# A change to a kernel

A Trainium2 kernel in raw Bass. Each change is traced through the code before it is run; then its result is given, and at the end why.

## The inputs

From the reference program:

~~~python
kernel_name = 'mk_seq_preln_d1_jaxref_r8_e2c8a8'
~~~

The reference program's inputs, by name, type and shape:

~~~text
L0_attn_x: float32 [8, 256, 128]
L0_attn_Wqkv: float32 [3072, 128]
L0_attn_bqkv: float32 [3072]
L0_attn_Wout: float32 [128, 1024]
L0_attn_bout: float32 [128]
L0_attn_rel_k_emb: float32 [129, 64]
L0_attn_rel_v_emb: float32 [129, 64]
L0_attn_alphas_raw: float32 [3, 16]
L0_ffn_base_w: float32 [128, 128]
L0_ffn_base_b: float32 [128]
L0_ffn_lora_A: float32 [128, 8]
L0_ffn_lora_B: float32 [8, 8, 128]
L0_ffn_router_w: float32 [8, 128]
L0_ffn_router_b: float32 [8]
~~~

## The kernel

This version passes the check below. Parts that the changes do not touch are left out, as marked.

~~~python
import numpy as np
import concourse.bass as bass
from concourse import mybir
from contextlib import ExitStack
def preln_attention_ffn(nc: bass.Bass, x_d, wqkv_d, bqkv_d, wout_d, bout_d, relk_d, relv_d, relvc_d, alphas_d,
                        wffn_d, bffn_d, lorab_d, out_d):
    f32, bf16 = mybir.dt.float32, mybir.dt.bfloat16
    ALU, ACT = mybir.AluOpType, mybir.ActivationFunctionType
    AX = mybir.AxisListType
    B, N, DIM = x_d.shape
    P = 128
    VOCAB, DH = relv_d.shape
    MAXREL = (VOCAB - 1) // 2
    NP = wqkv_d.shape[1] // (3 * P)
    ORDER = alphas_d.shape[1] // NP
    TOPK = 32
    ROUNDS = TOPK // 8
    SCALE = DH ** -0.5
    E_ = 8
    R_ = lorab_d.shape[0] // E_
    SCALING = 16 / R_
    EPS = 1e-5
    T = N // P
    TILES = B * T
    PAIRS = B * NP
    HEADS = 2 * PAIRS
    LOW = -3.0e38
    STEEP = 2.0 ** 64
    WIN = 192
    FILL = MAXREL - 1
    DYN = P + FILL
    ROW = 2 * DYN + P
    LEFT = MAXREL
    AROW = 2 * WIN + 2 * MAXREL
    REST = E_ + R_
    FFN = DIM + REST
    DRING = 4
    band_d = [nc.dram_tensor(f"band_scratch{i}", (P, 2 * ROW), f32).ap() for i in range(2)]
    diag_d = [nc.dram_tensor(f"diag_scratch{i}", (P, AROW), f32).ap() for i in range(DRING)]
    ctx = ExitStack()
    with ctx:
        def sb(name, shape, dt=f32):
            return ctx.enter_context(nc.sbuf_tensor(name, shape, dt))
        def sem(name):
            return ctx.enter_context(nc.semaphore(name))
        ident = sb("ident", [P, P])
# ... lines 47 to 95 left out
        y_sb, yn, ynT, o_sb = x_sb, xn, xnT, xn
        ffn = sb("ffn", [P, TILES, FFN])
        warm = sb("warm", [P, 1])
# ... lines 99 to 109 left out
        def pb(name):
            return ctx.enter_context(nc.psum_tensor(name, [P, 512], f32))
        ps_qk, ps_p0, ps_p1, ps_s0, ps_s1, ps_a, ps_d, ps_y = (
            pb(n) for n in ("ps_qk", "ps_p0", "ps_p1", "ps_s0", "ps_s1", "ps_a", "ps_d", "ps_y"))
        ps_p, ps_s = [ps_p0, ps_p1], [ps_s0, ps_s1]
        ps_v, ps_r1, ps_r2, ps_r3, ps_rows = ps_qk, ps_d, ps_p1, ps_p0, ps_d
# ... lines 116 to 128 left out
        skew_in = [sem(f"skew_in{i}") for i in range(4)]
        s_ready, s_saved, s_added = sem("s_ready"), sem("s_saved"), sem("s_added")
        top_step, nmax_done = sem("top_step"), sem("nmax_done")
        limit_done, ramp_done, pen_added = sem("limit_done"), sem("ramp_done"), sem("pen_added")
# ... lines 133 to 135 left out
        t_ready, t_saved = sem("t_ready"), sem("t_saved")
        g_ready, g_saved, clipped = sem("g_ready"), sem("g_saved"), sem("clipped")
        v_ready, v_saved = sem("v_ready"), sem("v_saved")
        r1_ready, r2_ready, r3_ready = sem("r1_ready"), sem("r2_ready"), sem("r3_ready")
        r1_saved, r2_saved, r3_saved = sem("r1_saved"), sem("r2_saved"), sem("r3_saved")
        rows_ready, rows_saved = sem("rows_ready"), sem("rows_saved")
        proj_done, yp_saved, y_done, var2_done = sem("proj_done"), sem("yp_saved"), sem("y_done"), sem("var2_done")
        rstd2_done, shift_done, yn_done = sem("rstd2_done"), sem("shift_done"), sem("yn_done")
        ynT_ready, ynT_saved, layer_ready, layer_saved = (
            sem(n) for n in ("ynT_ready", "ynT_saved", "layer_ready", "layer_saved"))
        last_root, last_yn, last_ynT, last_f = sem("last_root"), sem("last_yn"), sem("last_ynT"), sem("last_f")
        f_ready, f_saved, last_f_saved = sem("f_ready"), sem("f_saved"), sem("last_f_saved")
        lmax_done, gate_exp = sem("lmax_done"), sem("gate_exp")
        z_done, zT_ready, zT_saved = sem("z_done"), sem("zT_ready"), sem("zT_saved")
        l_ready, o_done = sem("l_ready"), sem("o_done")
        by_done, warmed = sem("by_done"), sem("warmed")
        out_sent = sem("out_sent")
        block = ctx.enter_context(nc.Block())
        def on(p):
            return 0 <= p < PAIRS
        def past(p):
            return min(p + 1, PAIRS)
        def reach(eng, semaphore, value):
            if value > 0:
                eng.wait_ge(semaphore, value)
        def ring(eng, semaphores, i):
            if i >= 0:
                eng.wait_ge(semaphores[i % len(semaphores)], 16 * (i // len(semaphores) + 1))
        SLOTS = range(-3, PAIRS + 4)
        MADE = 1 + 1 + 1 + 4 + 1 + 1 + 1 + 1 + 1
        INSIDE = B - 2
        DONE = TILES - T
        GROUPS = TILES // 4
        @block.sync
        def _(sp):
# ... lines 171 to 194 left out
            def load_ffn():
                for dst, src in ((wffn[:], wffn_d), (bffn[:, 0:DIM + E_], bffn_d.to_broadcast([P, DIM + E_])),
                                 (lorab[0:E_ * R_, :], lorab_d), (lorab[E_ * R_:P, :], lorab_d)):
                    sp.dma_start(dst, src).then_inc(ffn_in, 16)
            def send_a(g):
                sp.wait_ge(normed, T * (g + 1))
                if g < DRING:
                    sp.wait_ge(scratch_zero, 16 * (2 + DRING))
                ring(sp, diag_in, g - DRING)
                src = bass.AP(a_sb[g % 3][:].tensor, 0, [[T * N, P], [N + MAXREL, T], [1, WIN]])
                dst = bass.AP(diag_d[g % DRING].tensor, LEFT, [[AROW, P], [WIN, T], [1, WIN]])
                sp.dma_start(dst, src).then_inc(diag_out[g % DRING], 16)
            def fetch_diagonals(g):
                p = g // 2
                ring(sp, diag_out, g)
                reach(sp, g_ready, p - 1)
                src = bass.AP(diag_d[g % DRING].tensor, 0, [[AROW + 1, P], [LEFT + WIN + 1, T], [1, P]])
                sp.dma_start(diag[p % 2][:, g % 2, :, :], src).then_inc(diag_in[g % DRING], 16)
            def slot(q):
                if on(q + 1):
                    p = q + 1
                    reach(sp, s_added, 2 * (p - 1))
                    for h in range(2):
                        ring(sp, band_out, 2 * p + h)
                        src = bass.AP(band_d[p % 2].tensor, h * ROW + P - 1, [[2 * ROW - 1, P], [DYN, T], [1, WIN]])
                        sp.dma_start(skew[p % 2][:, h, :, :], src).then_inc(skew_in[(2 * p + h) % 4], 16)
                if on(q - 1):
                    send_a(2 * q - 2)
                    fetch_diagonals(2 * q - 2)
                if on(q + 2):
                    p = q + 2
                    for h in range(2):
                        sp.wait_ge(band_filled, p + 1)
                        ring(sp, skew_in, 2 * p + h - 4)
                        dst = bass.AP(band_d[p % 2].tensor, h * ROW, [[2 * ROW, P], [DYN + P, T], [1, DYN]])
                        sp.dma_start(dst, band[p % 2][:, h, :].rearrange("p (t c) -> p t c", t=T)
                                     ).then_inc(band_out[(2 * p + h) % 4], 16)
                if on(q - 1):
                    send_a(2 * q - 1)
                    fetch_diagonals(2 * q - 1)
            for q in SLOTS:
                slot(q)
# ... lines 237 to 245 left out
        def _(pool):
            nc.gpsimd.memset(ones[:], 1.0).then_inc(made, 1)
            nc.gpsimd.memset(zeros[:], 0.0).then_inc(made, 1)
            pool.wait_ge(made, 2)
            nc.gpsimd.affine_select(out=ident[:], in_=ones[:], compare_op=ALU.is_equal, fill=0.0, base=0,
                                    pattern=[[-1, P]], channel_multiplier=1).then_inc(made, 1)
            for h in range(2):
# ... lines 253 to 258 left out
            nc.gpsimd.memset(bffn[:, DIM + E_:FFN], 0.0).then_inc(made, 1)
            nc.gpsimd.memset(warm[:], 1.0).then_inc(made, 1)
            nc.gpsimd.memset(halves[:], -0.5).then_inc(made, 1)
            nc.gpsimd.memset(eps[:], EPS).then_inc(made, 1)
            def add_skew(g):
                p = g // 2
                ring(pool, skew_in, g)
                pool.wait_ge(s_saved, g + 1)
                near = bass.AP(s_sb[g % 4][:].tensor, 0, [[T * N, P], [N + MAXREL, T], [1, WIN]])
                nc.gpsimd.tensor_tensor(near, near, skew[p % 2][:, g % 2, :, :], ALU.add).then_inc(s_added, 1)
            def negative_max(g):
                pool.wait_ge(top_step, 14 * g + 2)
                reach(pool, exp_done, T * (g - 1))
                nc.gpsimd.tensor_scalar(nmax[g % 2][:], top8[g % 2][:, :, 0], -1.0, 1.0, ALU.mult,
                                        ALU.mult).then_inc(nmax_done, 1)
            def scale_limit(g):
                pool.wait_ge(top_step, 14 * (g + 1))
                reach(pool, ramp_done, T * (g - 1))
                nc.gpsimd.tensor_scalar(limit[g % 2][:], top8[g % 2][:, :, TOPK - 1], STEEP, 1.0, ALU.mult,
                                        ALU.mult).then_inc(limit_done, 1)
            def fill_band(p):
                pool.wait_ge(band_saved, 2 * (p + 1))
                edges = bass.AP(band[p % 2][:].tensor, FILL, [[2 * T * DYN, P], [T * DYN, 2], [2 * P - 1, 2], [0, FILL]])
                beyond = bass.AP(band[p % 2][:].tensor, 0, [[2 * T * DYN, P], [T * DYN, 2], [FILL + 2 * P, 2], [1, FILL]])
                nc.gpsimd.tensor_scalar(beyond, edges, 1.0, 1.0, ALU.mult, ALU.mult).then_inc(band_filled, 1)
            def add_penalty(g):
                pool.wait_ge(ramp_done, T * (g + 1))
                nc.gpsimd.tensor_tensor(s_sb[g % 4][:], s_sb[g % 4][:], pen[g % 2][:], ALU.subtract).then_inc(pen_added, 1)
            def normalise(g):
                pool.wait_ge(rinv_done, g + 1)
                for t in range(T):
                    nc.gpsimd.tensor_scalar(a_sb[g % 3][:, t, :], a_sb[g % 3][:, t, :], rinv[g % 2][:, t:t + 1], 1.0,
                                            ALU.mult, ALU.mult).then_inc(normed, 1)
            def clip_block(p):
                pool.wait_ge(t_saved, 2 * p + 2)
                reach(pool, r1_ready, 2 * (p - 1))
                src = bass.AP(aT[p % 4][:].tensor, MAXREL, [[2 * T * N, P], [T * N, 2], [N + MAXREL, T], [1, MAXREL]])
                nc.gpsimd.tensor_tensor(clip[p % 2][:], src, mask[:], ALU.mult).then_inc(clipped, 1)
# ... lines 297 to 302 left out
            def second_variance(b):
                i = slice(T * b, T * (b + 1))
                pool.wait_ge(row_stats, 2 * TILES + 2 * T * (b + 1))
                nc.gpsimd.tensor_scalar(rstd[:, i], mv[:, i, 1], EPS, 1.0, ALU.add, ALU.mult).then_inc(var2_done, 1)
                nc.gpsimd.tensor_scalar(shift[:, i], mv[:, i, 0], -1.0, 1.0, ALU.mult, ALU.mult).then_inc(var2_done, 1)
            def second_scale(b):
                i = slice(T * b, T * (b + 1))
                pool.wait_ge(var2_done, 2 * (b + 1))
                nc.gpsimd.tensor_tensor(rstd[:, i], rstd[:, i], halves[:], ALU.pow).then_inc(rstd2_done, 1)
            def second_shift(b):
                i = slice(T * b, T * (b + 1))
                pool.wait_ge(rstd2_done, b + 1)
                nc.gpsimd.tensor_tensor(shift[:, i], shift[:, i], rstd[:, i], ALU.mult).then_inc(shift_done, 1)
# ... lines 316 to 320 left out
            def second_steps(q):
                b = q // NP - 1
                if b >= 0 and q % NP == 5:
                    second_variance(b)
                if b >= 0 and q % NP == 6:
                    second_scale(b)
                if b >= 0 and q % NP == 7:
                    second_shift(b)
                    second_normal(b, 0)
                if b >= 1 and q % NP == 0:
                    second_normal(b - 1, 1)
            def add_projection(b):
                i = slice(T * b, T * (b + 1))
                pool.wait_ge(yp_saved, b + 1)
                nc.gpsimd.tensor_tensor(y_sb[:, i, :], y_sb[:, i, :], yp_sb[:], ALU.add).then_inc(y_done, 1)
            def slot(q):
                if on(q - 1):
                    scale_limit(2 * q - 1)
                if on(q - 2):
                    clip_block(q - 2)
                if on(q):
                    negative_max(2 * q)
                if on(q - 1):
                    add_penalty(2 * q - 1)
                if on(q + 2):
                    fill_band(q + 2)
                if on(q):
                    add_skew(2 * q + 1)
                if on(q - 1):
                    normalise(2 * q - 1)
                if on(q):
                    scale_limit(2 * q)
                    negative_max(2 * q + 1)
                if 1 <= q <= NP:
                    scale_wout(q - 1, 0, 2)
                if q >= NP + 4 and q % NP == 4:
                    add_projection(q // NP - 1)
                second_steps(q)
                if on(q):
                    add_penalty(2 * q)
                if on(q + 1):
                    add_skew(2 * q + 2)
                if 1 <= q <= NP:
                    scale_wout(q - 1, 2, ORDER)
                if on(q):
                    normalise(2 * q)
            def add_base(a, e):
                nc.gpsimd.tensor_tensor(y_sb[:, a:e, :], y_sb[:, a:e, :], ffn[:, a:e, 0:DIM], ALU.add).then_inc(by_done, 1)
# ... lines 369 to 385 left out
            clip_block(q)
            pool.wait_ge(normed, T * HEADS)
            for i, (a, e) in enumerate(((0, T * INSIDE // 2), (T * INSIDE // 2, T * INSIDE), (T * INSIDE, DONE))):
                pool.wait_ge(f_saved, i + 1)
# ... lines 390 to 393 left out
        def _(act):
# ... lines 395 to 397 left out
            act.wait_ge(var_done, 1)
            nc.scalar.activation(std[:, 0:4], mv[:, 0:4, 1], ACT.Sqrt).then_inc(std_done, 1)
            def save_xnT(g):
                act.wait_ge(xnT_ready, g + 1)
                nc.scalar.copy(xnT[:, g * 4 * P:(g + 1) * 4 * P], ps_y[:]).then_inc(xnT_saved, 1)
            def save_aT(g):
                p = g // 2
                act.wait_ge(t_ready, g + 1)
                reach(act, r3_ready, 2 * (p - 3))
                nc.scalar.copy(aT[p % 4][:, g % 2, :, :].rearrange("p c n -> p (c n)"), ps_a[:]).then_inc(t_saved, 1)
            def ramp(g):
                act.wait_ge(limit_done, g + 1)
                reach(act, pen_added, g - 1)
                for t in range(T):
                    nc.scalar.activation(pen[g % 2][:, t, :], s_sb[g % 4][:, t, :], ACT.Relu, bias=limit[g % 2][:, t:t + 1],
                                         scale=-STEEP).then_inc(ramp_done, 1)
            def exponent(g):
                act.wait_ge(pen_added, g + 1)
                act.wait_ge(nmax_done, g + 1)
                reach(act, t_ready, g - 2)
                ring(act, diag_out, g - 3)
                reach(act, rinv_done, g - 1)
                for t in range(T):
                    nc.scalar.activation(a_sb[g % 3][:, t, :], s_sb[g % 4][:, t, :], ACT.Exp, bias=nmax[g % 2][:, t:t + 1],
                                         scale=1.0, accum_out=rsum[g % 2][:, t:t + 1]).then_inc(exp_done, 1)
            def last_exponent(g):
                act.wait_ge(s_added, g + 1)
                act.wait_ge(nmax_done, g + 1)
                act.wait_ge(t_ready, g - 2)
                ring(act, diag_out, g - 3)
                for t in range(T):
                    nc.scalar.activation(a_sb[g % 3][:, t, :], s_sb[g % 4][:, t, :], ACT.Exp, bias=nmax[g % 2][:, t:t + 1],
                                         scale=1.0).then_inc(exp_done, 1)
            def save_queries(p):
                hp = p % NP
                if p == 0:
                    act.wait_ge(q0_ready, 1)
                else:
                    act.wait_ge(qk_ready, p + 1)
                reach(act, s_ready, 2 * (p - 2))
                nc.scalar.activation(q_sb[p % 3][:], ps_qk[:, 0:N], ACT.Identity, bias=bqkv[:, hp, 0:1],
                                     scale=1.0).then_inc(qk_saved, 1)
                if p == 0:
                    act.wait_ge(qk_ready, 1)
                ps_k = ps_a[:, 0:N] if p == 0 else ps_qk[:, N:2 * N]
                nc.scalar.activation(k_sb[p % 3][:], ps_k, ACT.Identity, bias=kcol[:, hp:hp + 1],
                                     scale=SCALE).then_inc(qk_saved, 1)
            def save_band(p):
                for h in range(2):
                    ring(act, band_out, 2 * p + h - 4)
                    act.wait_ge(p_ready, 2 * p + h + 1)
                    nc.scalar.copy(band[p % 2][:, h, FILL:FILL + 2 * P], ps_p[h][:, 0:2 * P]).then_inc(band_saved, 1)
            def save_scores(p):
                for h in range(2):
                    act.wait_ge(s_ready, 2 * p + h + 1)
                    reach(act, exp_done, T * (2 * p + h - 3))
                    nc.scalar.copy(s_sb[(2 * p + h) % 4][:].rearrange("p t n -> p (t n)"), ps_s[h][:]).then_inc(s_saved, 1)
            def save_diagonals(p):
                act.wait_ge(g_ready, p + 1)
                reach(act, r1_ready, 2 * (p - 1))
                nc.scalar.copy(diagT[p % 2][:].rearrange("p h t n -> p (h t n)"), ps_d[:]).then_inc(g_saved, 1)
            def save_values(p):
                act.wait_ge(v_ready, p + 1)
                reach(act, r1_ready, 2 * (p - 1))
                nc.scalar.copy(v_sb[p % 2][:].rearrange("p t d -> p (t d)"), ps_v[:, 0:N]).then_inc(v_saved, 1)
            def save_first(p, r1):
                hp = p % NP
                act.wait_ge(r1_ready, 2 * p + 2)
                reach(act, proj_done, p - 2)
                for t in range(T):
                    nc.scalar.activation(r1T[p % 3][:, t * P:(t + 1) * P], r1[:, t * P:(t + 1) * P], ACT.Identity,
                                         bias=rcol[:, hp, t:t + 1], scale=1.0).then_inc(r1_saved, 1)
            def save_second(p):
                act.wait_ge(r2_ready, 2 * p + 2)
                reach(act, proj_done, p - 1)
                nc.scalar.copy(r2T[p % 2][:], ps_r2[:, 0:N]).then_inc(r2_saved, 1)
            def save_third(p):
                act.wait_ge(r3_ready, 2 * p + 2)
                reach(act, proj_done, p - 1)
                nc.scalar.copy(r3T[p % 2][:], ps_r3[:, 0:N]).then_inc(r3_saved, 1)
            def save_rows(q):
                i = q - 2
                a, e = (0 if on(q - 2) else 1), (2 if on(q - 3) else 1)
                act.wait_ge(rows_ready, i + 1)
                reach(act, r2_ready, 2 * (i - 1))
                reach(act, r3_ready, 2 * (i - 2))
                nc.scalar.copy(rows[i % 2][:, a:e, :, :].rearrange("p r t d -> p (r t d)"),
                               ps_rows[:, a * N:e * N]).then_inc(rows_saved, 1)
            def save_rows_of(r, i, count):
                act.wait_ge(rows_ready, count)
                nc.scalar.copy(rows[i][:, r, :, :].rearrange("p t d -> p (t d)"), ps_rows[:, r * N:(r + 1) * N]
                               ).then_inc(rows_saved, 1)
            def save_ynT(b):
                act.wait_ge(ynT_ready, b + 1)
                nc.scalar.copy(ynT[:, T * b * P:T * (b + 1) * P], ps_p0[:, N:2 * N]).then_inc(ynT_saved, 1)
            def save_layer(b, t):
                act.wait_ge(layer_ready, T * b + t + 1)
                nc.scalar.copy(ffn[:, T * b + t, :], ps_p1[:, N:N + FFN]).then_inc(layer_saved, 1)
            def second_steps(q):
                b = q // NP - 2
                if 0 <= b < INSIDE and q % NP == 1:
                    save_ynT(b)
                if 0 <= b < INSIDE and q % NP in (2, 3):
                    save_layer(b, q % NP - 2)
            def save_projection(b):
                act.wait_ge(proj_done, NP * (b + 1))
                reach(act, y_done, b)
                nc.scalar.copy(yp_sb[:].rearrange("p t d -> p (t d)"), ps_y[:, 0:T * DIM]).then_inc(yp_saved, 1)
            def slot(q):
                if on(q - 1):
                    ramp(2 * q - 1)
                if on(q + 3):
                    save_queries(q + 3)
                if on(q + 2):
                    save_band(q + 2)
                late, tight = not on(q + 3), not on(q + 2)
                if late:
                    save_diagonals(q - 2)
                if on(q - 1):
                    exponent(2 * q - 1)
                    save_aT(2 * q - 2)
                if on(q - 2) and not late:
                    save_diagonals(q - 2)
                if on(q + 1):
                    save_scores(q + 1)
                if tight:
                    if q < PAIRS - 1:
                        save_second(q - 3)
                        save_third(q - 4)
                    save_first(q - 2, ps_r1)
                    ramp(2 * q)
                    save_rows(q)
                    save_aT(2 * q - 1)
                    save_values(q - 1)
                    exponent(2 * q)
                    if q < PAIRS - 1:
                        save_second(q - 2)
                        save_third(q - 3)
                    return
                if on(q):
                    ramp(2 * q)
                if on(q - 3):
                    save_second(q - 3)
                if on(q - 4):
                    save_third(q - 4)
                if on(q - 2):
                    save_first(q - 2, ps_r1)
                second_steps(q)
                if late:
                    save_aT(2 * q - 1)
                    save_values(q - 1)
                if on(q):
                    exponent(2 * q)
                if on(q - 1) and not late:
                    save_aT(2 * q - 1)
                    save_values(q - 1)
                if on(q - 2):
                    save_rows(q)
                if q >= NP + 3 and q % NP == 3:
                    save_projection(q // NP - 1)
            def gate_weights(i, a, e):
                act.wait_ge(lmax_done, i + 1)
                nc.scalar.activation(gate[:, a:e, :], gate[:, a:e, :], ACT.Exp).then_inc(gate_exp, 1)
            def save_zT(i, a, e):
                act.wait_ge(zT_ready, i + 1)
                nc.scalar.mul(zT[:, a:e, :].rearrange("p b n -> p (b n)"), ps_z[i][:, 0:(e - a) * P],
                              SCALING).then_inc(zT_saved, 1)
# ... lines 565 to 567 left out
            act.wait_ge(var_done, 2)
            nc.scalar.activation(std[:, 4:TILES], mv[:, 4:TILES, 1], ACT.Sqrt).then_inc(std_done, 1)
            for q in (-2, -1):
                save_band(q + 2)
                if on(q + 1):
                    save_scores(q + 1)
                save_queries(q + 3)
            act.wait_ge(late_in, 16 * 8)
            nc.scalar.activation(al[:], al[:], ACT.Exp, scale=-1.0).then_inc(alpha_exp, 1)
            act.wait_ge(relv_done, 2 * T + 1)
            for q in range(0, PAIRS):
                slot(q)
                if 0 <= q < GROUPS - 1:
                    save_xnT(q + 1)
            last_exponent(2 * PAIRS - 1)
            save_values(PAIRS - 1)
            save_ynT(INSIDE)
            q = PAIRS
            save_diagonals(q - 2)
            save_aT(2 * q - 2)
            save_second(q - 3)
            save_third(q - 4)
            save_first(q - 2, ps_r1)
            save_aT(2 * q - 1)
            save_rows(q)
            gate_weights(0, 0, DONE)
            nc.scalar.activation(warm[:, 0:1], warm[:, 0:1], ACT.Sqrt).then_inc(warmed, 1)
            save_second(q - 2)
            save_third(q - 3)
            act.wait_ge(r3_ready, 2 * (q - 3))
            save_rows_of(1, (q - 1) % 2, q)
            save_diagonals(q - 1)
            save_first(q - 1, ps_s1)
            save_third(q - 2)
            act.wait_ge(r2_ready, 2 * (q - 2))
            save_rows_of(0, (q - 1) % 2, q + 1)
            save_second(q - 1)
            act.wait_ge(r3_ready, 2 * (q - 2))
            save_rows_of(1, q % 2, q + 2)
            save_zT(0, 0, 4)
            save_third(q - 1)
            save_zT(1, 4, B - 1)
            act.wait_ge(row_stats, 4 * TILES)
            nc.scalar.activation(std[:, DONE:TILES], mv[:, DONE:TILES, 1], ACT.Sqrt, bias=eps[:, 0:1]).then_inc(last_root, 1)
            act.wait_ge(warmed, 1)
            nc.scalar.activation(warm[:, 0:1], warm[:, 0:1], ACT.Exp).then_inc(warmed, 1)
            act.wait_ge(last_f, 2 * T)
            nc.scalar.copy(ffn[:, DONE:TILES, 0:DIM], ps_p0[:, 0:T * DIM].rearrange("p (t c) -> p t c", t=T)
                           ).then_inc(last_f_saved, 1)
            gate_weights(1, DONE, TILES)
            save_zT(2, B - 1, B)
        @block.vector
        def _(dve):
            steps = [0]
            def own(ins):
                steps[0] += 1
                ins.then_inc(dve_p, 1)
                dve.wait_ge(dve_p, steps[0])
# ... lines 626 to 656 left out
            STEPS = T * (2 * ROUNDS - 1)
            def divide(g):
                dve.wait_ge(exp_done, T * (g + 1))
                reach(dve, normed, T * (g - 1))
                nc.vector.reciprocal(rinv[g % 2][:], rsum[g % 2][:]).then_inc(rinv_done, 1)
            def top(g):
# ... lines 663 to 667 left out
                for n in range(ROUNDS):
                    for t in range(T):
                        src = s[:, t, :] if n == 0 else work[t][:, (n - 1) % 2, :]
                        if n:
                            dve.wait_ge(top_step, step - T + 1)
                        nc.vector.max(m[:, t, 8 * n:8 * n + 8], src).then_inc(top_step, 1)
                        step += 1
                    if n < ROUNDS - 1:
                        for t in range(T):
                            src = s[:, t, :] if n == 0 else work[t][:, (n - 1) % 2, :]
                            dve.wait_ge(top_step, step - T + 1)
                            nc.vector.match_replace(work[t][:, n % 2, :], m[:, t, 8 * n:8 * n + 8], src,
                                                    LOW).then_inc(top_step, 1)
                            step += 1
                    if n == 2 and g > 0:
                        divide(g - 1)
            def add_projection(b):
# ... lines 685 to 714 left out
            def add_layer_bias(a, e):
                dve.wait_ge(f_ready, 1)
                nc.vector.tensor_tensor(ffn[:, a:e, :], ps_s0[:, 0:T * FFN].rearrange("p (t c) -> p t c", t=T),
                                        bffn[:].unsqueeze(1).to_broadcast([P, T, FFN]), ALU.add).then_inc(f_saved, 1)
            def gate_logits(a, e, logits):
                own(nc.vector.tensor_reduce(lmax[:, a:e], logits, AX.X, ALU.max))
                nc.vector.tensor_tensor(gate[:, a:e, :], logits, lmax[:, a:e].unsqueeze(2).to_broadcast([P, e - a, E_]),
                                        ALU.subtract).then_inc(lmax_done, 1)
# ... lines 723 to 750 left out
            dve.wait_ge(ffn_in, 64)
            add_bias(0, T * INSIDE // 2)
            add_bias(T * INSIDE // 2, T * INSIDE)
            add_layer_bias(T * INSIDE, DONE)
            dve.wait_ge(f_saved, 3)
            gate_logits(0, DONE, ffn[:, 0:DONE, DIM:DIM + E_])
# ... lines 757 to 761 left out
            for i in range(DONE, TILES):
                nc.vector.tensor_scalar(yn[:, i, :], y_sb[:, i, :], mv[:, i, 0:1], rstd[:, i:i + 1],
                                        ALU.subtract, ALU.mult).then_inc(last_yn, 1)
            dve.wait_ge(ynT_ready, B)
            nc.vector.tensor_copy(ynT[:, DONE * P:TILES * P], ps_y[:, 0:T * P]).then_inc(last_ynT, 1)
            send_rows(0, 0, 4, (0,))
            dve.wait_ge(last_f, T)
# ... lines 769 to 775 left out
        def _(pe):
            mm, transpose = nc.tensor.matmul, nc.tensor.transpose
            def normal_columns(g):
                pe.wait_ge(xn_done, 4 * (g + 1))
                reach(pe, xnT_saved, g)
                for i in range(4):
                    last = transpose(ps_y[:, i * P:(i + 1) * P], xn[:, 4 * g + i, :], ident[:])
                last.then_inc(xnT_ready, 1)
            def attention_columns(g):
                pe.wait_ge(normed, T * (g + 1))
                reach(pe, t_saved, g)
                for c in range(T):
                    for t in range(T):
                        last = transpose(ps_a[:, c * N + t * P:c * N + (t + 1) * P],
                                         a_sb[g % 3][:, t, c * P:(c + 1) * P], ident[:])
                last.then_inc(t_ready, 1)
            def queries_and_keys(p):
                b, hp = divmod(p, NP)
                pe.wait_ge(xnT_saved, b // 2 + 1)
                if p == 0:
                    pe.wait_ge(w_in, 16)
                ps_k = ps_a[:, 0:N] if p == 0 else ps_qk[:, N:2 * N]
                if p == 2:
                    pe.wait_ge(w_in2, 16)
# ... lines 800 to 804 left out
                mm(ps_k, wqkv[:, hp, P:2 * P], xnT[:, b * N:(b + 1) * N], start=True,
                   stop=True).then_inc(qk_ready, 1)
            def values(p):
                b, hp = divmod(p, NP)
                pe.wait_ge(qk_saved, 2 * past(p + 4))
                reach(pe, v_saved, p)
                for c in range(T):
                    last = mm(ps_v[:, c * P:(c + 1) * P], xnT[:, b * N + c * P:b * N + (c + 1) * P],
                              wqkv[:, hp, 2 * P:3 * P], start=True, stop=True)
                last.then_inc(v_ready, 1)
# ... lines 815 to 827 left out
            def scores(p):
                pe.wait_ge(qk_saved, 2 * p + 2)
                reach(pe, s_saved, 2 * p)
                for t in range(T):
                    for h in range(2):
                        d = slice(h * DH, (h + 1) * DH)
                        last = mm(ps_s[h][:, t * N:(t + 1) * N], q_sb[p % 3][d, t * P:(t + 1) * P], k_sb[p % 3][d, :],
                                  start=True, stop=True)
                        if t == T - 1:
                            last.then_inc(s_ready, 1)
            def diagonal_columns(p):
                for g in (2 * p, 2 * p + 1):
                    ring(pe, diag_in, g)
                reach(pe, rows_saved, p if p < PAIRS - 1 else p + 1)
                for h in range(2):
                    for t in range(T):
                        last = transpose(ps_d[:, (h * T + t) * P:(h * T + t + 1) * P], diag[p % 2][:, h, t, :], ident[:])
                last.then_inc(g_ready, 1)
            def value_part(p, r1):
                pe.wait_ge(v_saved, p + 1)
                pe.wait_ge(t_saved, 2 * p + 2)
                for c in range(T):
                    for h in range(2):
                        d = slice(h * DH, (h + 1) * DH)
                        mm(r1[d, 0:N], v_sb[p % 2][:, c, d], aT[p % 4][:, h, c, :], start=(c == 0), stop=False)
            def relative_part(p, r1):
                pe.wait_ge(g_saved, p + 1)
                pe.wait_ge(clipped, p + 1)
                for t in range(T):
                    for h in range(2):
                        d = slice(h * DH, (h + 1) * DH)
                        mm(r1[d, t * P:(t + 1) * P], relv[:, t, :], diagT[p % 2][:, h, t, :], start=False, stop=False)
                for h in range(2):
                    d = slice(h * DH, (h + 1) * DH)
                    mm(r1[d, MAXREL:MAXREL + P], clipv[:], clip[p % 2][:, h, :, :].rearrange("p t n -> p (t n)"),
                       start=False, stop=True).then_inc(r1_ready, 1)
            def first_power(p):
                pe.wait_ge(g_saved, p + 1)
                value_part(p, ps_r1)
                relative_part(p, ps_r1)
            def next_power(ps, r, i, p, ready):
                for c in range(T):
                    for h in range(2):
                        d = slice(h * DH, (h + 1) * DH)
                        last = mm(ps[d, 0:N], r[:, i, c, d], aT[p % 4][:, h, c, :], start=(c == 0), stop=(c == T - 1))
                        if c == T - 1:
                            last.then_inc(ready, 1)
            def project(p, parts=range(ORDER)):
                b, hp = divmod(p, NP)
                pe.wait_ge(wk_done, ORDER * min(p + 1, NP))
                for i in parts:
                    r = (r1T[p % 3], r2T[p % 2], r3T[p % 2])[i]
                    if i == 0:
                        pe.wait_ge(r1_saved, 2 * p + 2)
                        if hp == 0:
                            reach(pe, yp_saved, b)
                            for t in range(T):
                                mm(ps_y[:, t * DIM:(t + 1) * DIM], ident[:], bout[:], start=(t == 0), stop=False)
                    elif i == 1:
                        pe.wait_ge(r2_saved, p + 1)
                    else:
                        pe.wait_ge(r3_saved, p + 1)
                    for t in range(T):
                        last = mm(ps_y[:, t * DIM:(t + 1) * DIM], r[:, t * P:(t + 1) * P], wk[:, i, hp, :],
                                  start=False, stop=(hp == NP - 1 and i == ORDER - 1 and t == T - 1))
                    if i == ORDER - 1:
                        last.then_inc(proj_done, 1)
            def second_power(p):
                pe.wait_ge(rows_saved, p + 1 if p < PAIRS - 1 else p + 2)
                pe.wait_ge(band_saved, 2 * past(p + 5))
                reach(pe, r2_saved, p)
                next_power(ps_r2, rows[p % 2], 0, p, r2_ready)
            def third_power(p):
                pe.wait_ge(rows_saved, p + 2 if p < PAIRS - 1 else p + 3)
                pe.wait_ge(band_saved, 2 * past(p + 6))
                reach(pe, r3_saved, p)
                next_power(ps_r3, rows[(p + 1) % 2], 1, p, r3_ready)
            def powers_back(q):
                pe.wait_ge(r1_saved, 2 * past(q - 2))
                reach(pe, r2_saved, q - 2)
                for i, r in ((0, r1T[(q - 2) % 3]), (1, r2T[(q - 3) % 2])):
                    if on(q - 2 - i):
                        for t in range(T):
                            last = transpose(ps_rows[:, (i * T + t) * P:(i * T + t + 1) * P], r[:, t * P:(t + 1) * P],
                                             ident[:])
                last.then_inc(rows_ready, 1)
            def power_back(r, source):
                for t in range(T):
                    last = transpose(ps_rows[:, (r * T + t) * P:(r * T + t + 1) * P], source[:, t * P:(t + 1) * P], ident[:])
                last.then_inc(rows_ready, 1)
            def second_columns(b):
                pe.wait_ge(yn_done, T * (b + 1))
                reach(pe, ynT_saved, b)
                for t in range(T):
                    last = transpose(ps_p0[:, N + t * P:N + (t + 1) * P], yn[:, T * b + t, :], ident[:])
                last.then_inc(ynT_ready, 1)
            def layer(b, t):
                pe.wait_ge(ffn_in, 64)
                pe.wait_ge(ynT_saved, b + 1)
                reach(pe, layer_saved, T * b + t)
                i = T * b + t
                mm(ps_p1[:, N:N + FFN], ynT[:, i * P:(i + 1) * P], wffn[:], start=True, stop=True).then_inc(layer_ready, 1)
            def second_steps(q):
                b = q // NP - 2
                if 0 <= b < INSIDE and q % NP == 1:
                    second_columns(b)
                if 0 <= b < INSIDE and q % NP in (2, 3):
                    layer(b, q % NP - 2)
            def slot(q):
                second_steps(q)
                if on(q + 3):
                    queries_and_keys(q + 3)
                if on(q + 2):
                    relative_keys(q + 2)
                if on(q + 1):
                    scores(q + 1)
                late, tight = not on(q + 3), not on(q + 2)
                if late:
                    diagonal_columns(q - 2)
                if on(q - 1):
                    attention_columns(2 * q - 2)
                if on(q - 2) and not late:
                    diagonal_columns(q - 2)
                if on(q - 3) and q < PAIRS - 1:
                    second_power(q - 3)
                if on(q - 4) and q < PAIRS - 1:
                    third_power(q - 4)
                if on(q - 2):
                    first_power(q - 2)
                if tight:
                    project(q - 4)
                    powers_back(q)
                    attention_columns(2 * q - 1)
                    values(q - 1)
                    second_power(q - 2)
                    third_power(q - 3)
                    return
                if on(q - 1):
                    attention_columns(2 * q - 1)
                    values(q - 1)
                if on(q - 4):
                    project(q - 4)
                if on(q - 2):
                    powers_back(q)
            def middle_columns(i, a, e):
                pe.wait_ge(z_done, 1 if e < B else 2)
                pe.wait_ge((v_saved, t_saved, rows_saved)[i], (PAIRS, HEADS, PAIRS + 2)[i])
                for b in range(a, e):
                    last = transpose(ps_z[i][:, (b - a) * P:(b - a + 1) * P],
                                     z_sb[:, T * b:T * (b + 1), :, :].rearrange("p t e r -> p (t e r)"), ident[:])
                last.then_inc(zT_ready, 1)
            def experts(i, a, e):
                pe.wait_ge(zT_saved, i + 1)
                for b in range(a, e):
                    for t in range(T):
                        z = slice(t * E_ * R_, (t + 1) * E_ * R_)
                        last = mm(ps_l[T * i + t][:, (b - a) * DIM:(b - a + 1) * DIM], zT[z, b, :], lorab[z, :],
                                  start=True, stop=True)
                        if b == e - 1:
                            last.then_inc(l_ready, 1)
            pe.wait_ge(made, MADE)
            normal_columns(0)
            queries_and_keys(0)
            for q in (-2, -1):
                relative_keys(q + 2)
                if on(q + 1):
                    scores(q + 1)
                queries_and_keys(q + 3)
            pe.wait_ge(relv_done, 2 * T + 1)
            for q in range(0, PAIRS):
                slot(q)
                if 0 <= q < GROUPS - 1:
                    normal_columns(q + 1)
            q = PAIRS
            values(q - 1)
            second_columns(INSIDE)
            diagonal_columns(q - 2)
            attention_columns(2 * q - 2)
            first_power(q - 2)
            attention_columns(2 * q - 1)
            pe.wait_ge(ynT_saved, INSIDE + 1)
            for t in range(T):
                i = T * INSIDE + t
                last = mm(ps_s0[:, t * FFN:(t + 1) * FFN], ynT[:, i * P:(i + 1) * P], wffn[:], start=True, stop=True)
            last.then_inc(f_ready, 1)
            powers_back(q)
            project(q - 4)
            second_power(q - 2)
            third_power(q - 3)
            pe.wait_ge(s_saved, HEADS)
            value_part(q - 1, ps_s1)
            pe.wait_ge(rows_saved, q - 1)
            pe.wait_ge(r2_saved, q - 1)
            power_back(1, r2T[(q - 2) % 2])
            project(q - 3, (0, 1))
            diagonal_columns(q - 1)
            project(q - 3, (2,))
            relative_part(q - 1, ps_s1)
            third_power(q - 2)
            pe.wait_ge(r1_saved, 2 * q)
            power_back(0, r1T[(q - 1) % 3])
            project(q - 2, (0, 1))
            second_power(q - 1)
            middle_columns(0, 0, 4)
            pe.wait_ge(r2_saved, q)
            power_back(1, r2T[(q - 1) % 2])
            project(q - 2, (2,))
            project(q - 1, (0,))
            third_power(q - 1)
            middle_columns(1, 4, B - 1)
            project(q - 1, (1, 2))
            pe.wait_ge(f_saved, 3)
            experts(0, 0, 4)
            experts(1, 4, B - 1)
            pe.wait_ge(r3_saved, q)
            pe.wait_ge(r2_saved, q)
            for t in range(T):
                mm(ps_p1[:, t * REST:(t + 1) * REST], ident[:], bffn[:, DIM:FFN], start=(t == 0), stop=False)
            for t in range(T):
                mm(ps_p0[:, t * DIM:(t + 1) * DIM], ident[:], bffn[:, 0:DIM], start=(t == 0), stop=False)
            pe.wait_ge(last_yn, T)
            pe.wait_ge(y_done, B)
            for t in range(T):
                last = transpose(ps_y[:, t * P:(t + 1) * P], yn[:, DONE + t, :], ident[:])
            last.then_inc(ynT_ready, 1)
            pe.wait_ge(last_ynT, 1)
            for t in range(T):
                i = DONE + t
                mm(ps_p1[:, t * REST:(t + 1) * REST], ynT[:, i * P:(i + 1) * P], wffn[:, DIM:FFN], start=False,
                   stop=(t == T - 1)).then_inc(last_f, 1)
            for t in range(T):
                i = DONE + t
                mm(ps_p0[:, t * DIM:(t + 1) * DIM], ynT[:, i * P:(i + 1) * P], wffn[:, 0:DIM], start=False,
                   stop=(t == T - 1)).then_inc(last_f, 1)
            middle_columns(2, B - 1, B)
            experts(2, B - 1, B)
def kernel(L0_attn_x, L0_attn_Wqkv, L0_attn_bqkv, L0_attn_Wout, L0_attn_bout, L0_attn_rel_k_emb,
           L0_attn_rel_v_emb, L0_attn_alphas_raw, L0_ffn_base_w, L0_ffn_base_b, L0_ffn_lora_A, L0_ffn_lora_B,
# ... lines 1066 to 1092 left out
    for name, a in ins.items():
        a = np.ascontiguousarray(a)
        arrays[f"in_{name}"] = a
        args.append(nc.dram_tensor(f"in_{name}", a.shape, mybir.dt.from_np(a.dtype), kind="ExternalInput").ap())
    args.append(nc.dram_tensor("out_0", f["x"].shape, mybir.dt.float32, kind="ExternalOutput").ap())
    preln_attention_ffn(nc, *args)
    r = run_bass_kernel_spmd(nc, [arrays], core_ids=[0])
    return r.results[0]["out_0"]
~~~

## The check

Each version is built for the chip and then run in the instruction-level simulator with its race detector on. The run must end, and the outputs must be finite and agree with the reference within bounds. A version can fail by a data race, a semaphore race, a deadlock, NaN or inf, wrong values, a read of memory that it has not written, or a refusal by the build. The simulator fills memory that was never written with NaN and refuses most reads of bytes that still belong to an earlier tile. The race detector takes semaphore waits and drains, with what follows from them, as order. Queue order serves between TensorE's matmuls and transposes, except in the row-tile case below; on another engine it does not order a compute instruction's write after an earlier compute instruction's read, whatever the distance. It also counts as data races, when nothing orders them, two engines on one PSUM bank and 32-partition quadrant, reads included; two matmuls from different row tiles of one tiling mode into one bank and quadrant; and two Pool instructions in which different Q7 cores both read or both write the same 16 partitions, the cores being counted from each operand's start partition. A wait on an engine's compute instruction covers its earlier compute instructions. Most reads of SBUF or PSUM bytes last written under another tensor's name are refused, padding included.

## Change 1, to the kernel above

~~~diff
--- before.py
+++ after.py
@@ -218,6 +218,12 @@
                         ring(sp, band_out, 2 * p + h)
                         src = bass.AP(band_d[p % 2].tensor, h * ROW + P - 1, [[2 * ROW - 1, P], [DYN, T], [1, WIN]])
                         sp.dma_start(skew[p % 2][:, h, :, :], src).then_inc(skew_in[(2 * p + h) % 4], 16)
+                if q == PAIRS:
+                    send_a(2 * q - 2)
+                    send_a(2 * q - 1)
+                    fetch_diagonals(2 * q - 2)
+                    fetch_diagonals(2 * q - 1)
+                    return
                 if on(q - 1):
                     send_a(2 * q - 2)
                     fetch_diagonals(2 * q - 2)
@@ -510,30 +516,41 @@
                     save_queries(q + 3)
                 if on(q + 2):
                     save_band(q + 2)
-                late, tight = not on(q + 3), not on(q + 2)
-                if late:
+                late = not on(q + 3)
+                if q == PAIRS - 2:
+                    save_aT(2 * q - 2)
+                    exponent(2 * q - 1)
                     save_diagonals(q - 2)
+                    save_scores(q + 1)
+                    save_second(q - 3)
+                    save_third(q - 4)
+                    save_first(q - 2, ps_r1)
+                    ramp(2 * q)
+                    save_values(q - 1)
+                    save_rows(q)
+                    save_aT(2 * q - 1)
+                    exponent(2 * q)
+                    save_second(q - 2)
+                    save_third(q - 3)
+                    return
+                if q == PAIRS - 1:
+                    save_aT(2 * q - 2)
+                    save_diagonals(q - 2)
+                    exponent(2 * q - 1)
+                    save_first(q - 2, ps_r1)
+                    save_values(q - 1)
+                    save_rows(q)
+                    ramp(2 * q)
+                    save_aT(2 * q - 1)
+                    exponent(2 * q)
+                    return
                 if on(q - 1):
                     exponent(2 * q - 1)
                     save_aT(2 * q - 2)
-                if on(q - 2) and not late:
+                if on(q - 2):
                     save_diagonals(q - 2)
                 if on(q + 1):
                     save_scores(q + 1)
-                if tight:
-                    if q < PAIRS - 1:
-                        save_second(q - 3)
-                        save_third(q - 4)
-                    save_first(q - 2, ps_r1)
-                    ramp(2 * q)
-                    save_rows(q)
-                    save_aT(2 * q - 1)
-                    save_values(q - 1)
-                    exponent(2 * q)
-                    if q < PAIRS - 1:
-                        save_second(q - 2)
-                        save_third(q - 3)
-                    return
                 if on(q):
                     ramp(2 * q)
                 if on(q - 3):
@@ -579,33 +596,33 @@
                 slot(q)
                 if 0 <= q < GROUPS - 1:
                     save_xnT(q + 1)
-            last_exponent(2 * PAIRS - 1)
-            save_values(PAIRS - 1)
-            save_ynT(INSIDE)
             q = PAIRS
+            last_exponent(2 * q - 1)
+            save_second(q - 3)
+            save_third(q - 4)
+            save_values(q - 1)
             save_diagonals(q - 2)
             save_aT(2 * q - 2)
-            save_second(q - 3)
-            save_third(q - 4)
+            save_ynT(INSIDE)
             save_first(q - 2, ps_r1)
             save_aT(2 * q - 1)
             save_rows(q)
             gate_weights(0, 0, DONE)
-            nc.scalar.activation(warm[:, 0:1], warm[:, 0:1], ACT.Sqrt).then_inc(warmed, 1)
             save_second(q - 2)
+            save_diagonals(q - 1)
             save_third(q - 3)
             act.wait_ge(r3_ready, 2 * (q - 3))
             save_rows_of(1, (q - 1) % 2, q)
-            save_diagonals(q - 1)
             save_first(q - 1, ps_s1)
-            save_third(q - 2)
             act.wait_ge(r2_ready, 2 * (q - 2))
             save_rows_of(0, (q - 1) % 2, q + 1)
+            save_third(q - 2)
             save_second(q - 1)
             act.wait_ge(r3_ready, 2 * (q - 2))
             save_rows_of(1, q % 2, q + 2)
+            save_third(q - 1)
             save_zT(0, 0, 4)
-            save_third(q - 1)
+            nc.scalar.activation(warm[:, 0:1], warm[:, 0:1], ACT.Sqrt).then_inc(warmed, 1)
             save_zT(1, 4, B - 1)
             act.wait_ge(row_stats, 4 * TILES)
             nc.scalar.activation(std[:, DONE:TILES], mv[:, DONE:TILES, 1], ACT.Sqrt, bias=eps[:, 0:1]).then_inc(last_root, 1)
@@ -838,7 +855,7 @@
             def diagonal_columns(p):
                 for g in (2 * p, 2 * p + 1):
                     ring(pe, diag_in, g)
-                reach(pe, rows_saved, p if p < PAIRS - 1 else p + 1)
+                reach(pe, rows_saved, p)
                 for h in range(2):
                     for t in range(T):
                         last = transpose(ps_d[:, (h * T + t) * P:(h * T + t + 1) * P], diag[p % 2][:, h, t, :], ident[:])
@@ -942,8 +959,8 @@
                 if on(q + 1):
                     scores(q + 1)
                 late, tight = not on(q + 3), not on(q + 2)
-                if late:
-                    diagonal_columns(q - 2)
+                if q == PAIRS - 1:
+                    project(q - 4)
                 if on(q - 1):
                     attention_columns(2 * q - 2)
                 if on(q - 2) and not late:
@@ -952,13 +969,16 @@
                     second_power(q - 3)
                 if on(q - 4) and q < PAIRS - 1:
                     third_power(q - 4)
+                if late:
+                    diagonal_columns(q - 2)
                 if on(q - 2):
                     first_power(q - 2)
                 if tight:
-                    project(q - 4)
+                    values(q - 1)
+                    if q < PAIRS - 1:
+                        project(q - 4)
                     powers_back(q)
                     attention_columns(2 * q - 1)
-                    values(q - 1)
                     second_power(q - 2)
                     third_power(q - 3)
                     return
@@ -999,11 +1019,13 @@
                 if 0 <= q < GROUPS - 1:
                     normal_columns(q + 1)
             q = PAIRS
+            project(q - 4, (0, 1))
             values(q - 1)
             second_columns(INSIDE)
             diagonal_columns(q - 2)
             attention_columns(2 * q - 2)
             first_power(q - 2)
+            project(q - 4, (2,))
             attention_columns(2 * q - 1)
             pe.wait_ge(ynT_saved, INSIDE + 1)
             for t in range(T):
@@ -1011,40 +1033,40 @@
                 last = mm(ps_s0[:, t * FFN:(t + 1) * FFN], ynT[:, i * P:(i + 1) * P], wffn[:], start=True, stop=True)
             last.then_inc(f_ready, 1)
             powers_back(q)
-            project(q - 4)
-            second_power(q - 2)
-            third_power(q - 3)
             pe.wait_ge(s_saved, HEADS)
             value_part(q - 1, ps_s1)
-            pe.wait_ge(rows_saved, q - 1)
+            second_power(q - 2)
+            diagonal_columns(q - 1)
+            third_power(q - 3)
+            pe.wait_ge(g_saved, q)
             pe.wait_ge(r2_saved, q - 1)
             power_back(1, r2T[(q - 2) % 2])
+            relative_part(q - 1, ps_s1)
             project(q - 3, (0, 1))
-            diagonal_columns(q - 1)
-            project(q - 3, (2,))
-            relative_part(q - 1, ps_s1)
-            third_power(q - 2)
+            pe.wait_ge(rows_saved, q)
             pe.wait_ge(r1_saved, 2 * q)
             power_back(0, r1T[(q - 1) % 3])
-            project(q - 2, (0, 1))
+            third_power(q - 2)
             second_power(q - 1)
-            middle_columns(0, 0, 4)
+            project(q - 3, (2,))
+            project(q - 2, (0,))
             pe.wait_ge(r2_saved, q)
             power_back(1, r2T[(q - 1) % 2])
-            project(q - 2, (2,))
-            project(q - 1, (0,))
+            project(q - 2, (1, 2))
             third_power(q - 1)
+            project(q - 1, (0, 1))
+            middle_columns(0, 0, 4)
+            project(q - 1, (2,))
             middle_columns(1, 4, B - 1)
-            project(q - 1, (1, 2))
             pe.wait_ge(f_saved, 3)
             experts(0, 0, 4)
-            experts(1, 4, B - 1)
             pe.wait_ge(r3_saved, q)
             pe.wait_ge(r2_saved, q)
             for t in range(T):
                 mm(ps_p1[:, t * REST:(t + 1) * REST], ident[:], bffn[:, DIM:FFN], start=(t == 0), stop=False)
             for t in range(T):
                 mm(ps_p0[:, t * DIM:(t + 1) * DIM], ident[:], bffn[:, 0:DIM], start=(t == 0), stop=False)
+            experts(1, 4, B - 1)
             pe.wait_ge(last_yn, T)
             pe.wait_ge(y_done, B)
             for t in range(T):
~~~

### Trace

1. The diff, in order (K = PAIRS, T = 2).
- SP slot K: both `send_a`, then both `fetch_diagonals`, then return (`diag_out`, `diag_in`, `diag_d`).
- ACT slots: K-2 and K-1 get own sequences; K-3 takes `save_diagonals` after `save_aT`.
- ACT tail: `save_second(K-3)` and `save_third(K-4)` go ahead, `save_ynT(INSIDE)` goes later; saves of the last pairs and the warm Sqrt move.
- PE `diagonal_columns`: the last pair waits for `rows_saved` K-1 instead of K.
- PE slots: late `diagonal_columns` moves after the powers; `values` and `project` move.
- PE tail: `project(K-4)` is split, the last powers, transposes and projections are reordered, `experts(1)` goes after the bias matmuls. Banks: `ps_d` (= r1, rows), `ps_p1` (= r2), `ps_p0` (= r3), `ps_y`, `ps_s1`.

2. SP: can sending head 2K-1 before fetching head 2K-2 block? `send_a(2K-1)` waits for `normed` 4K and for `diag_in` of head 2K-5, fetched in slot K-2. The last exponent waits for `t_ready` 2K-3 and `diag_out` of head 2K-4, both earlier. The first user of head 2K-2's diagonals is `diagonal_columns(K-1)`, after `attention_columns(2K-1)` on PE. The fetch's `g_ready` K-2 comes from pair K-3 in slot K-1. No cycle appears.

3. Slot K-3. PE runs `second_power(K-6)`, needing `rows_saved` K-5 from slot K-4, and `third_power(K-7)`, needing `band_saved` 2K from `save_band(K-1)`, earlier on ACT. Then come the diagonals of K-5. ACT saves attention first and diagonals second, the same order as PE.

4. Slot K-2. ACT `save_second(K-5)` waits for `proj_done` K-6 and gets it from `project(K-7)` in slot K-3. `save_second(K-4)` waits for K-5, which `project(K-6)` supplies before `second_power(K-4)`. That power needs `rows_saved` K-3, given by `save_rows(K-2)`. Every wait has its source ahead of it.

5. Slot K-1. `project(K-5)` needs `r3_saved` K-4, from `save_third(K-5)` at the end of ACT slot K-2. `powers_back(K-1)` needs `r2_saved` K-3, from `save_second(K-4)`, also there. PE then issues `second_power(K-3)` and `third_power(K-4)`; their saves are the first work after `last_exponent` in the tail.

6. The weakened wait: does `diagonal_columns(K-1)` overwrite unsaved rows in `ps_d`? Its predecessor there is `powers_back(K)`, whose `save_rows(K)` makes `rows_saved` K-1. The wait asks for K-1. The later `power_back(1, ...)` follows `pe.wait_ge(g_saved, q)`, and `power_back(0, ...)` follows `rows_saved` K. The next one follows `second_power(K-1)`, which waits for K+1. This bank is ordered.

7. Tail rings. `save_rows_of(1, (K-1)%2, K)` waits for `r3_ready` 2(K-3), covering the old reader `third_power(K-4)`. aside, `save_second(K-1)` waits for `proj_done` K-2; `project(K-3, (2,))` needs `r3_saved` K-2, saved before it. `third_power(K-1)` needs `rows_saved` K+2, from `save_rows_of(1, K%2, K+2)`. No deadlock.

8. `ps_p0` at the start of the tail. PE runs:
`project(q - 4, (0, 1))`, `values(q - 1)`, `second_columns(INSIDE)`.
The last writes `ps_p0[:, N + t * P:...]`, while `save_third(K-4)` reads `ps_r3[:, 0:N]`, and `ps_r3` is `ps_p0`. The columns are disjoint, but bank and quadrants are the same. The Trainium skill's PSUM page says that a TensorE write and a ScalarE read on one bank and quadrant collide even at different columns.

9. What ordered the pair before? Old ACT ran `save_ynT(INSIDE)`, waiting for `ynT_ready` INSIDE+1, ahead of `save_third(K-4)`. The read thus came after the transposes by a wait. Now ACT runs `last_exponent`, `save_second(K-3)`, `save_third(K-4)`, `save_values`, `save_diagonals`, `save_aT(2K-2)`, `save_ynT`. Before `save_third` finishes, nothing there waits for `ynT_ready` INSIDE+1.

10. Is the read instead ordered before the transposes? PE's waits, by value:
- `project(K-4, (0, 1))`: `wk_done` 24, long met, and `r1_saved` 2(K-3) and `r2_saved` K-3, both met in slot K-2. `r3_saved` is waited only by part 2, moved after `first_power(K-2)`.
- `values(K-1)`: `qk_saved` 2K, long met, and `v_saved` K-1, which is `save_values(K-2)` in ACT slot K-1. The new `save_values(K-1)` is v_saved K and is not waited.
- `second_columns(INSIDE)`: `ynT_saved` INSIDE, from an earlier batch, and `yn_done` T*(INSIDE+1).
None implies `r3_saved` K-3.

11. Could `yn_done` carry the order? It comes from Pool's `second_normal`, partly left out, as is part of Pool's tail. The ACT signals following `save_third(K-4)`, up to `save_ynT`, are `r3_saved` itself, `v_saved` K, `g_saved` K-1 and `t_saved` 2K-1. The last two need PE work behind `second_columns`, so waiting for them before `yn_done` would hang. The printed Pool functions wait for neither of the first two. On the printed lines no path exists.

12. Is the opposite path possible through `last_exponent` or `save_third`'s own waits? They are `s_added`, `nmax_done`, `t_ready` 2K-3, `diag_out`, `r3_ready` 2(K-3) and `proj_done` K-5. The PE ones are issued before `second_columns`; the score and maximum ones do not take `ynT_ready` in any printed line. The pair is unordered both ways.

13. Slots compare differently: with `second_columns(b)` at the head of slot q, `powers_back(q-1)` has waited for `save_first(q-3)`, behind `save_third(q-5)` on ACT. The tail has no such wait between `third_power(K-4)` and the transposes.

14. Remaining places. `value_part(K-1, ps_s1)` keeps `s_saved` HEADS. `relative_part` follows it on PE with other banks' groups between, which leaves `ps_s1`'s written bits alone. `experts(1)` now follows the bias groups' start; `ps_l`'s definition is left out, so its banks are not judged.

15. Weighing: counts and rings hold, no hang is visible. The fault is the `ps_p0` pair, ACT's `save_third(K-4)` read against PE's `second_columns(INSIDE)` write, unordered on every schedule as far as the printed lines show. The expected report is a PSUM bank data race.

Verdict before the run: it fails with a data race (chance of passing: 9 in 100).

### Result

The version failed with a data race.

~~~text
PsumBankConflict: PSUM bank conflict (core 0): PE WRITE(ps_p0) and the earlier Activation READ(ps_p0) both use PSUM bank 1, partitions 0-31, and nothing orders them: the earlier instruction is Activation instruction #1489 and engine PE is only synchronized with Activation instructions through #1482.
Prior Instruction I-7897 : ACT TensorCopy wait:S[proj_done]>=59 out=[dt.float32@r3T0_set:[[256, 128], [1, 256]]] in=[dt.float32@ps_p0_set:[[512, 128], [1, 256]]]  update:S[r3_saved]++1
Current Instruction I-17867 :  PE Matmult wait:S[ynT_saved]>=6 out=[dt.float32@ps_p0_set+256:[[512, 128], [1, 128]]] in=[dt.float32@ident_set:[[128, 128], [1, 128]], dt.float32@xn_set+1536:[[2048, 128], [1, 128]]] start_tensor_calc=True stop_tensor_calc=True is_transpose=True tile_size=(128, 128) tile_position=(0, 0) 
~~~

## Trying a fix

Steps 8 to 12 found it. With `PAIRS` 64, `proj_done` 59 marks `save_third(60)`, reading bank 1 as `ps_p0`; `ynT_saved` 6 marks `second_columns(INSIDE)`. The moved `save_ynT(INSIDE)` removed the order. PE needs `r3_saved` 61 first; waiting there keeps the reordering.

~~~diff
--- before.py
+++ after.py
@@ -1022,4 +1022,5 @@
             project(q - 4, (0, 1))
             values(q - 1)
+            pe.wait_ge(r3_saved, q - 3)
             second_columns(INSIDE)
             diagonal_columns(q - 2)
~~~

`save_third(K-4)` raises `r3_saved` to K-3, so its read ends before the transposes. It needs `third_power(K-4)`, `second_power(K-3)` and `project(K-5)`, all from slot K-1, and `last_exponent`, whose printed waits need no tail work on PE. The count holds. The left-out Vector order and the banks of `ps_l` for the moved `experts(1)` may still hide a fault, but a pass is likelier. Chance of passing: 82 in 100.

The patched version passed the check.

The run confirms the cause: with `pe.wait_ge(r3_saved, q - 3)` the reported pair is ordered and no second fault shows; the patched version was not run on a chip. The patch cures the fault and keeps every reordering. It gives up overlap: PE's queue from `second_columns(INSIDE)` on now stands behind `last_exponent`, `save_second(q - 3)` and `save_third(q - 4)`. On the printed lines, putting ACT's `save_ynT(INSIDE)` ahead of `save_third(q - 4)` again would also order the pair, at the price of taking back that part of the reordering; that version was not run.

## Why change 1 failed

The deciding rule, in the PSUM page of the Trainium skill and in the check's text, is that two engines may not use one bank and quadrant unordered, disjoint columns included. Before the change, ACT's `save_ynT(INSIDE)` stood ahead of `save_third(q - 4)` and waited for the transposes, so the read came after them.

On a chip, overlap raises `PSUM_COLLISION`, with wrong data likely in the read; whether this pair overlaps in time is not run.

The trace in hindsight. Steps 8 to 10 decided it and hold: same bank through `ps_r3`, the lost `save_ynT` order, and no PE wait reaching `r3_saved` K-3.

Step 11 rested partly on left-out lines, `second_normal` and Pool's tail; the message settles that `yn_done` puts no order between the read and the transposes. The patched version keeps the SP slot, the `rows_saved` K-1 wait and the reordered tail, which settles steps 2 to 7 for the check. It also keeps the moved `experts(1, 4, B - 1)`, left unjudged in step 14.

To carry over. When an engine's PSUM copies are reordered, list for each copy the other engine's accesses to the same physical bank and quadrant under every alias, and find the wait that still orders them, even where the columns are disjoint.
